# A change to a kernel

A Trainium2 kernel in Tile for eight cores. Each change is traced through the code before it is run; then its result is given, and at the end why.

## The inputs

From the reference program:

~~~python
kernel_name = 'mk_adaln_d1_jaxref_r8_ed7e6e'
~~~

The reference program's inputs, by name, type and shape, before any split over the cores:

~~~text
L0_attn_x: bfloat16 [16, 512, 128]
L0_attn_norm_g: bfloat16 [128]
L0_attn_norm_b: bfloat16 [128]
L0_attn_f_Win: bfloat16 [512, 128]
L0_attn_f_convw: bfloat16 [256, 1, 4]
L0_attn_f_convb: bfloat16 [256]
L0_attn_f_Wx: bfloat16 [40, 256]
L0_attn_f_Wdt: bfloat16 [256, 8]
L0_attn_f_bdt: bfloat16 [256]
L0_attn_f_Alog: bfloat16 [256, 16]
L0_attn_f_D: bfloat16 [256]
L0_attn_f_Wout: bfloat16 [128, 256]
L0_attn_b_Win: bfloat16 [512, 128]
L0_attn_b_convw: bfloat16 [256, 1, 4]
L0_attn_b_convb: bfloat16 [256]
L0_attn_b_Wx: bfloat16 [40, 256]
L0_attn_b_Wdt: bfloat16 [256, 8]
L0_attn_b_bdt: bfloat16 [256]
L0_attn_b_Alog: bfloat16 [256, 16]
L0_attn_b_D: bfloat16 [256]
L0_attn_b_Wout: bfloat16 [128, 256]
L0_ffn_gate_w: bfloat16 [128, 8]
L0_ffn_ew1: bfloat16 [8, 128, 256]
L0_ffn_ew2: bfloat16 [8, 128, 256]
L0_ffn_ew3: bfloat16 [8, 256, 128]
L0_ffn_sw1: bfloat16 [128, 256]
L0_ffn_sw2: bfloat16 [128, 256]
L0_ffn_sw3: bfloat16 [256, 128]
L0_c: bfloat16 [16, 128]
L0_wmod: bfloat16 [128, 768]
~~~

## The kernel

This version passes the check below.

~~~python
import concourse.bass as bass
import concourse.tile as tile
from concourse import mybir
F32 = mybir.dt.float32
BF = mybir.dt.bfloat16
ALU = mybir.AluOpType
ACT = mybir.ActivationFunctionType
ET = mybir.EngineType
PSUM = bass.MemoryType.PSUM
SH = ("core_a", "core_b", "hbm")
DIRS = ("f", "b")
LA = 12
NH = 3
def input_shard_spec():
    return {"L0_attn_x": (SH, None, None), "L0_c": (SH, None)}
def kernel(tc, ins, outs):
    with (
        tc.tile_pool(name="cst", bufs=1) as cst,
        tc.tile_pool(name="wk", bufs=2) as wk,
        tc.tile_pool(name="pb", bufs=3, space=PSUM) as pbp,
        tc.tile_pool(name="py", bufs=2, space=PSUM) as pyp,
        tc.tile_pool(name="pa", bufs=1, space=PSUM) as pap,
        tc.tile_pool(name="pm", bufs=2, space=PSUM) as pmp,
        tc.tile_pool(name="dr", bufs=1, space=bass.MemoryType.DRAM) as drp,
        tc.manual_schedule(engines={ET.Activation, ET.DVE, ET.Pool, ET.PE}),
    ):
        body(tc, ins, outs, cst, wk, pbp, pyp, pap, pmp, drp)
def body(tc, ins, outs, cst, wk, pbp, pyp, pap, pmp, drp):
    nc = tc.nc
    out = outs[0]
    nd = ins["L0_attn_x"]
    V, S, P, PE = nc.vector, nc.scalar, nc.gpsimd, nc.tensor
    def pm(dtype=F32, n=512):
        return pmp.tile([128, n], dtype, name="pm", tag="pm")
    def pb_(dtype=F32, n=512):
        return pbp.tile([128, n], dtype, name="pb", tag="pb")
    xs = [cst.tile([128, 4, 128], BF, name=f"xs{b}") for b in range(2)]
    def load_x(eng, b):
        eng.dma_start(xs[b][:].rearrange("p (c j) d -> p c j d", c=2), nd[b].rearrange("(c p j) d -> p c j d", c=2, p=128))
    cT = cst.tile([128, 2], BF, name="cT")
    nc.sync.dma_start(cT[:], ins["L0_c"][:, :].rearrange("b k -> k b"))
    load_x(nc.sync, 0)
    wmod = cst.tile([128, 768], BF, name="wmod")
    S.dma_start(wmod[:], ins["L0_wmod"][:, :])
    W = {}
    def load_w(eng, z):
        p = f"L0_attn_{z}_"
        w = W[z] = {}
        w["Win"] = cst.tile([128, 4, 128], BF, name=f"Win{z}")
        eng.dma_start(w["Win"][:], ins[p + "Win"][:, :].rearrange("(c e) d -> e c d", e=128))
        sm = w["sm"] = cst.tile([128, 2, 23], BF, name=f"sm{z}")
        eng.dma_start(sm[:, :, 0:4], ins[p + "convw"][:, :, :].rearrange("(h p) o j -> p h (o j)", p=128))
        eng.dma_start(sm[:, :, 4:5], ins[p + "convb"][:].rearrange("(h p o) -> p h o", p=128, o=1))
        w["Wx"] = cst.tile([40, 256], BF, name=f"Wx{z}")
        eng.dma_start(w["Wx"][:], ins[p + "Wx"][:, :])
        w["Wdt"] = cst.tile([128, 2, 8], BF, name=f"Wdt{z}")
        eng.dma_start(w["Wdt"][:], ins[p + "Wdt"][:, :].rearrange("(h p) r -> p h r", p=128))
        eng.dma_start(sm[:, :, 5:6], ins[p + "bdt"][:].rearrange("(h p o) -> p h o", p=128, o=1))
        eng.dma_start(sm[:, :, 6:7], ins[p + "D"][:].rearrange("(h p o) -> p h o", p=128, o=1))
        eng.dma_start(sm[:, :, 7:23], ins[p + "Alog"][:, :].rearrange("(h p) n -> p h n", p=128))
    ngb = cst.tile([128, 2], BF, name="ngb")
    load_w(nc.sync, "f")
    P.dma_start(ngb[:, 0:1], ins["L0_attn_norm_g"][:].rearrange("(p o) -> p o", o=1))
    P.dma_start(ngb[:, 1:2], ins["L0_attn_norm_b"][:].rearrange("(p o) -> p o", o=1))
    load_w(nc.sync, "b")
    load_x(nc.sync, 1)
    ones = cst.tile([128, 4], BF, name="ones")
    V.memset(ones[:], 1.0)
    one32 = cst.tile([128, 1], F32, name="one32")
    V.memset(one32[:], 1.0)
    idb = cst.tile([128, 128], BF, name="idb")
    idf = cst.tile([128, 128], F32, name="idf")
    def diag(o, i, n):
        P.affine_select(
            out=o, in_=i.unsqueeze(2).to_broadcast([128, n, 128]), pattern=[[0, n], [-1, 128]],
            base=0, channel_multiplier=1, compare_op=ALU.is_equal, fill=0.0)
    diag(idb[:].unsqueeze(1), ones[:, 0:1], 1)
    mhalf = cst.tile([128, 8], F32, name="mhalf")
    V.memset(mhalf[:], -0.5)
    ngf = cst.tile([128, 2], F32, name="ngf")
    xnT = [cst.tile([128, 518], BF, name=f"xnT{b}") for b in range(2)]
    for b in range(2):
        P.memset(xnT[b][:, 0:3], 0.0)
        P.memset(xnT[b][:, 515:518], 0.0)
    one_r = cst.tile([1, 128], BF, name="one_r")
    V.memset(one_r[:], 1.0)
    inc_r = cst.tile([1, 384], BF, name="inc_r")
    V.memset(inc_r[:], 0.0)
    V.memset(inc_r[:, 128:256], 1.0)
    sc = cst.tile([128, 2], F32, name="sc")
    S.activation(sc[:], mhalf[:, 0:2], ACT.Silu)
    S.activation(sc[:], cT[:], ACT.Silu)
    s2 = cst.tile([128, 2, 2], BF, name="s2")
    scb = [cst.tile([128, 2, 128], BF, name=f"scb{b}") for b in range(2)]
    mod = cst.tile([128, 2, 768], F32, name="mod")
    def mod_s():
        V.tensor_copy(s2[:, 0], sc[:])
        V.tensor_tensor(out=s2[:, 1], in0=sc[:], in1=s2[:, 0], op=ALU.subtract)
        for b in range(2):
            V.tensor_copy(scb[b][:], s2[:, :, b].unsqueeze(2).to_broadcast([128, 2, 128]))
    def mod_mm(b, q, pool=pm):
        ps = pool()
        PE.matmul(ps[:, 0:384], lhsT=one_r[:], rhs=inc_r[:], start=True, stop=False)
        for i in range(2):
            PE.matmul(ps[:, 0:384], lhsT=scb[b][:, i, :], rhs=wmod[:, q * 384:(q + 1) * 384], start=False, stop=(i == 1))
        S.activation(mod[:, b, q * 384:(q + 1) * 384], ps[:, 0:384], ACT.Copy)
    def M(b, i):
        return mod[:, b, i * 128:(i + 1) * 128]
    def bc4(b, i):
        return M(b, i).unsqueeze(1).to_broadcast([128, 4, 128])
    def gates():
        g = mod[:].rearrange("p b (i d) -> p b i d", i=6)[:, :, 2::3, :]
        sg = wk.tile([128, 2, 2, 128], F32, name="sg", tag="h2", bufs=1)
        ng = wk.tile([128, 2, 2, 128], F32, name="ng", tag="o1", bufs=1)
        V.tensor_scalar(out=sg[:], in0=g, scalar1=0.0, scalar2=2.0, op0=ALU.is_ge, op1=ALU.mult)
        V.tensor_scalar(out=ng[:], in0=g, scalar1=-1.0, scalar2=0.25, op0=ALU.mult, op1=ALU.max)
        V.tensor_tensor(out=ng[:], in0=ng[:], in1=g, op=ALU.max)
        V.scalar_tensor_tensor(out=g, in0=sg[:], scalar=-1.0, in1=ng[:], op0=ALU.add, op1=ALU.mult)
    def stats(src):
        st = wk.tile([128, 4, 6], F32, name="st")
        mv = wk.tile([128, 4, 2], F32, name="mv")
        rs = wk.tile([128, 4], F32, name="rs")
        for j in range(4):
            V.bn_stats(out=st[:, j, :], in_=src[:, j, :])
        for j in range(4):
            V.bn_aggr(out=mv[:, j, :], in_=st[:, j, :])
        V.tensor_scalar_add(rs[:], mv[:, :, 1], 1e-5)
        P.tensor_tensor(out=rs[:], in0=rs[:], in1=mhalf[:, 0:4], op=ALU.pow)
        return mv, rs
    def apply(dst, src, b, isc, ish, mv, rs):
        for j in range(4):
            V.scalar_tensor_tensor(out=dst[:, j, :], in0=src[:, j, :], scalar=mv[:, j, 0:1], in1=M(b, isc), op0=ALU.subtract, op1=ALU.mult)
        for j in range(4):
            V.scalar_tensor_tensor(out=dst[:, j, :], in0=dst[:, j, :], scalar=rs[:, j:j + 1], in1=M(b, ish), op0=ALU.mult, op1=ALU.add)
    xg = [cst.tile([128, 4, 128], F32, name=f"xg{b}") for b in range(2)]
    hs = {}
    sts = {}
    def norm1s(b):
        sts[b] = stats(xs[b])
    def norm1a(b):
        h = hs[b] = wk.tile([128, 4, 128], F32, name="h")
        apply(h, xs[b], b, 1, 0, *sts[b])
        sts[b] = stats(h)
    def norm2a(b):
        h = hs[b]
        xh = wk.tile([128, 4, 128], BF, name="xh", bufs=1)
        mv, rs = sts[b]
        for j in range(4):
            V.tensor_scalar(out=xh[:, j, :], in0=h[:, j, :], scalar1=mv[:, j, 0:1], scalar2=rs[:, j:j + 1], op0=ALU.subtract, op1=ALU.mult)
        sts[b, 0] = xh
    def norm2t(b):
        ps = sts[b, 1] = pm(BF)
        for j in range(4):
            PE.transpose(ps[:, j * 128:(j + 1) * 128], sts[b, 0][:, j, :], idb[:])
    def norm2b(b):
        S.activation(
            xnT[b][:, 3:515].rearrange("d (c p j) -> d c j p", c=2, j=2),
            sts[b, 1][:].rearrange("d (c j p) -> d c j p", c=2, j=2), ACT.Identity, scale=ngf[:, 0:1], bias=ngf[:, 1:2])
    def norm_x(b):
        V.tensor_tensor(out=xg[b][:], in0=hs[b][:], in1=bc4(b, 2), op=ALU.mult)
        V.tensor_tensor(out=xg[b][:], in0=xg[b][:], in1=xs[b][:], op=ALU.add)
    def prep_s(z):
        smf = W[z]["smf"] = cst.tile([128, 2, 23], F32, name=f"smf{z}")
        V.tensor_copy(smf[:, :, 0:5], W[z]["sm"][:, :, 0:5])
    def prep_s2(z):
        V.tensor_copy(W[z]["smf"][:, :, 5:23], W[z]["sm"][:, :, 5:23])
    def prep_d(z):
        w = W[z]
        for hf in range(2):
            dw = w["dw", hf] = wk.tile([128, 4, 128], BF, name="dw")
            diag(dw[:], w["smf"][:, hf, 0:4], 4)
    def prep_w(z):
        w = W[z]
        WT = w["WT"] = cst.tile([128, 2, 4, 128], BF, name=f"WT{z}")
        for hf in range(2):
            ps = pb_()
            for j in range(4):
                PE.matmul(ps[:, j * 128:(j + 1) * 128], lhsT=w["Win"][:, hf, :], rhs=w["dw", hf][:, j, :], start=True, stop=True)
            S.activation(WT[:, hf], ps[:].rearrange("p (j e) -> p j e", j=4), ACT.Copy)
    def prep_x(z):
        w = W[z]
        ps = pm(BF)
        for hf in range(2):
            PE.transpose(ps[:, hf * 40:(hf + 1) * 40], w["Wx"][:, hf * 128:(hf + 1) * 128], idb[0:40, 0:40])
        for hf in range(2):
            PE.transpose(ps[0:8, 128 + hf * 128:256 + hf * 128], w["Wdt"][:, hf, :], idb[:])
        WxT = w["WxT"] = cst.tile([128, 2, 40], BF, name=f"WxT{z}")
        WdT = w["WdT"] = cst.tile([8, 256], BF, name=f"WdT{z}")
        S.activation(WxT[:].rearrange("p h r -> p (h r)"), ps[:, 0:80], ACT.Copy)
        S.activation(WdT[:], ps[0:8, 128:384], ACT.Copy)
        ps = pm(BF)
        for hf in range(2):
            PE.transpose(ps[:, hf * 128:(hf + 1) * 128], w["Win"][:, 2 + hf, :], idb[:])
        WzT = w["WzT"] = cst.tile([128, 256], BF, name=f"WzT{z}")
        S.activation(WzT[:], ps[:, 0:256], ACT.Copy)
    def prep_D(z):
        dD = W[z]["dD"] = cst.tile([128, 2, 128], BF, name=f"dD{z}")
        diag(dD[:], W[z]["smf"][:, :, 6], 2)
    def prep_wout(z):
        w = W[z]
        Wout = cst.tile([128, 256], BF, name=f"Wout{z}")
        nc.sync.dma_start(Wout[:], ins[f"L0_attn_{z}_Wout"][:, :])
        ps = pm(BF)
        for hf in range(2):
            PE.transpose(ps[:, hf * 128:(hf + 1) * 128], Wout[:, hf * 128:(hf + 1) * 128], idb[:])
        WoT = cst.tile([128, 256], BF, name=f"WoT{z}")
        S.activation(WoT[:], ps[:, 0:256], ACT.Copy)
        w["WoG"] = [cst.tile([128, 2, 128], BF, name=f"WoG{z}{b}") for b in range(2)]
        for b in range(2):
            P.tensor_tensor(out=w["WoG"][b][:], in0=WoT[:].rearrange("p (h d) -> p h d", h=2),
                            in1=M(b, 2).unsqueeze(1).to_broadcast([128, 2, 128]), op=ALU.mult)
    u = [[cst.tile([128, 2, 512], BF, name=f"u{b}{zi}") for zi in range(2)] for b in range(2)]
    zs = [[cst.tile([128, 2, 512], BF, name=f"zs{b}{zi}") for zi in range(2)] for b in range(2)]
    def in_u(b, zi, hf, pool=pm):
        w = W[DIRS[zi]]
        ps = pool()
        for j in range(4):
            s = j if zi == 0 else 6 - j
            PE.matmul(ps[:], lhsT=w["WT"][:, hf, j, :], rhs=xnT[b][:, s:s + 512], start=(j == 0), stop=(j == 3))
        S.activation(u[b][zi][:, hf], ps[:], ACT.Silu, bias=w["smf"][:, hf, 4:5])
    def in_z(b, zi, hf, pool=pm):
        w = W[DIRS[zi]]
        ps = pool()
        PE.matmul(ps[:], lhsT=w["WzT"][:, hf * 128:(hf + 1) * 128], rhs=xnT[b][:, 3:515], start=True, stop=True)
        S.activation(zs[b][zi][:, hf], ps[:], ACT.Silu)
    dts = {}
    Bg = {}
    Cg = {}
    Cbt = {}
    xds = {}
    A = [cst.tile([128, 2, 16], F32, name=f"A{zi}") for zi in range(2)]
    cdr = drp.tile([2, 2, 16, 512], BF, name="cdr")
    def xproj(b, zi):
        w = W[DIRS[zi]]
        uu = u[b][zi]
        ps = pm()
        for hf in range(2):
            PE.matmul(ps[0:40, :], lhsT=w["WxT"][:, hf, :], rhs=uu[:, hf, :], start=(hf == 0), stop=(hf == 1))
        xds[b, zi, 1] = ps
        ps = xds[b, zi, 2] = pm()
        for tt in range(4):
            for hf in range(2):
                PE.matmul(ps[:, tt * 32:(tt + 1) * 32], lhsT=uu[:, hf, tt * 128:(tt + 1) * 128],
                          rhs=w["WxT"][:, hf, 8:40], start=(hf == 0), stop=(hf == 1))
    def xproj_e(b, zi):
        xd = xds[b, zi] = wk.tile([40, 512], BF, name="xd")
        V.tensor_copy(xd[:], xds[b, zi, 1][0:40, :])
        nc.sync.dma_start(cdr[zi, b], xd[24:40, :])
        ps = xds[b, zi, 2]
        pv = ps[:, 0:128].rearrange("p (t n) -> p t n", t=4)
        bg = Bg[b, zi] = wk.tile([128, 4, 4, 4], BF, name="Bg")
        V.tensor_copy(bg[:].rearrange("p g t n -> p t g n"), pv[:, :, 0:16].rearrange("p t (g n) -> p t g n", g=4))
        cg = Cg[b, zi] = wk.tile([128, 4, 4], BF, name="Cg")
        V.tensor_copy(cg[:], pv[:, :, 16::4])
    def load_C(b, zi, g):
        Cb = Cbt[b, zi, g] = cst.tile([128, 3, 512], BF, name="Cb", tag="Cb", bufs=5)
        nc.sync.dma_start(Cb[:], cdr[zi, b, 4 * g + 1:4 * g + 4].unsqueeze(0).to_broadcast([128, 3, 512]))
    def dtproj(b, zi, hf):
        w = W[DIRS[zi]]
        if hf == 0:
            dts[b, zi] = cst.tile([128, 2, 512], F32, name="dt", tag="dt", bufs=3)
        ps = pm()
        PE.matmul(ps[:], lhsT=w["WdT"][:, hf * 128:(hf + 1) * 128], rhs=xds[b, zi][0:8, :], start=True, stop=True)
        S.activation(dts[b, zi][:, hf], ps[:], ACT.Softplus, bias=w["smf"][:, hf, 5:6])
    dgt = {}
    dgc = {}
    duT = {}
    pys = {}
    a_t = {}
    b_t = {}
    hh_t = {}
    units = [(0, 0, 0), (0, 0, 1), (0, 1, 0), (0, 1, 1), (1, 0, 0), (1, 0, 1), (1, 1, 0), (1, 1, 1)]
    zdr = drp.tile([5, 128, 128, 16], BF, name="zdr")
    def zero_diag():
        zt = cst.tile([128, 128, 16], BF, name="dgt", tag="dgt", bufs=6)
        V.memset(zt[:], 0.0)
        for g in range(5):
            nc.sync.dma_start(zdr[g], zt[:])
    def diag_bc(b, zi, g):
        t = cst.tile([128, 128, 16], BF, name="dgt", tag="dgt", bufs=6)
        src = (Bg[b, zi][:, g] if g < 4 else Cg[b, zi][:]).rearrange("p t n -> p (t n)")
        if (b, zi) == (0, 0):
            tv = t[:].rearrange("p e r -> p (e r)").rearrange("p (r e) -> p r e", r=16)
            diag(tv, src, 16)
            dgt[b, zi, g] = lambda tt, q, tv=tv: tv[:, tt * 4 + q, :]
        else:
            dgt[b, zi, g] = lambda tt, q, t=t: t[:, :, tt * 4 + q]
            base = zdr[g]
            dd = bass.AP(tensor=base.tensor, offset=base.offset, ap=[[129 * 16, 128], [1, 16]])
            nc.sync.dma_start(dd, src)
            nc.sync.dma_start(t[:], zdr[g])
    def prep_unit(ui):
        b, zi, hf = units[ui]
        du = duT[ui, 0] = wk.tile([128, 512], BF, name="du", bufs=1)
        V.tensor_tensor(out=du[:], in0=dts[b, zi][:, hf], in1=u[b][zi][:, hf], op=ALU.mult)
    def prep_unit_t(ui):
        du = duT[ui, 0]
        ps = pm(BF)
        for tt in range(4):
            PE.transpose(ps[:, tt * 128:(tt + 1) * 128], du[:, tt * 128:(tt + 1) * 128], idb[:])
        duT[ui] = wk.tile([128, 512], BF, name="duT")
        S.activation(duT[ui][:], ps[:], ACT.Copy)
    def emit_a(k):
        ui, n = divmod(k, 16)
        b, zi, hf = units[ui]
        a_t[k] = cst.tile([128, 512], BF, name="a", tag="a", bufs=14)
        S.activation(a_t[k][:], dts[b, zi][:, hf], ACT.Exp, scale=A[zi][:, hf, n:n + 1])
    def loc(k):
        ui, n = divmod(k, 16)
        return (ui, n, *units[ui], *divmod(n, 4))
    def pb_mm(k):
        ui, n, b, zi, hf, g, q = loc(k)
        pb = b_t[k] = pb_()
        for tt in range(4):
            PE.matmul(pb[:, tt * 128:(tt + 1) * 128], lhsT=duT[ui][:, tt * 128:(tt + 1) * 128], rhs=dgt[b, zi, g](tt, q), start=True, stop=True)
    def scan(k):
        ui, n, b, zi, hf, g, q = loc(k)
        if q == 0:
            hh_t[ui, g, 0] = wk.tile([128, 512], BF, name="hq")
            dst = hh_t[ui, g, 0][:]
        else:
            if q == 1:
                hh_t[ui, g] = wk.tile([128, 3, 512], BF, name="hh", bufs=NH)
            dst = hh_t[ui, g][:, q - 1, :]
        a, pb = a_t[k], b_t[k]
        if zi == 0:
            V.tensor_tensor_scan(out=dst, data0=a[:], data1=pb[:], initial=0.0, op0=ALU.mult, op1=ALU.add)
        else:
            V.tensor_tensor_scan(out=dst[:, ::-1], data0=a[:, ::-1], data1=pb[:, ::-1], initial=0.0, op0=ALU.mult, op1=ALU.add)
    def c_trans(k):
        ui, n, b, zi, hf, g, q = loc(k)
        if n == 0:
            pys[ui] = pyp.tile([128, 512], F32, name="py")
            PE.matmul(pys[ui][:], lhsT=W[DIRS[zi]]["dD"][:, hf, :], rhs=u[b][zi][:, hf], start=True, stop=False, skip_group_check=True)
        ps = pm(BF)
        for tt in range(4):
            PE.transpose(ps[:, tt * 128:(tt + 1) * 128], hh_t[ui, g, 0][:, tt * 128:(tt + 1) * 128], idb[:])
        hqT = hh_t[ui, g, 1] = wk.tile([128, 512], BF, name="hqT")
        S.activation(hqT[:], ps[:], ACT.Copy)
    def c_mm(k):
        ui, n, b, zi, hf, g, q = loc(k)
        hqT = hh_t[ui, g, 1]
        for tt in range(4):
            PE.matmul(pys[ui][:, tt * 128:(tt + 1) * 128], lhsT=hqT[:, tt * 128:(tt + 1) * 128], rhs=dgt[b, zi, 4](tt, g), start=False, stop=False, skip_group_check=True)
    def h_c(k):
        ui, n, b, zi, hf, g, q = loc(k)
        hc = hh_t[ui, g, 2] = wk.tile([128, 3, 512], BF, name="hc")
        eng = V if k == 127 else P
        eng.tensor_tensor(out=hc[:], in0=hh_t[ui, g][:], in1=Cbt[b, zi, g][:], op=ALU.mult)
    def n_sum(k):
        ui, n, b, zi, hf, g, q = loc(k)
        for i in range(3):
            PE.matmul(pys[ui][:], lhsT=idb[:], rhs=hh_t[ui, g, 2][:, i, :], start=False, stop=(g == 3 and i == 2), skip_group_check=True)
    def fin_unit(ui):
        b, zi, hf = units[ui]
        V.tensor_tensor(out=zs[b][zi][:, hf], in0=zs[b][zi][:, hf], in1=pys[ui][:], op=ALU.mult)
    x1 = [cst.tile([128, 4, 128], F32, name=f"x1{b}") for b in range(2)]
    acc_bf = [cst.tile([128, 4, 128], BF, name=f"acc{b}") for b in range(2)]
    hT = cst.tile([128, 512], BF, name="hT")
    lT = cst.tile([128, 512], BF, name="lT")
    wg = cst.tile([128, 4, 8], F32, name="wg")
    xsT = cst.tile([128, 8, 512], BF, name="xsT")
    gw = cst.tile([128, 8], BF, name="gw")
    w1 = cst.tile([128, 9, 256], BF, name="w1")
    w2 = cst.tile([128, 9, 256], BF, name="w2")
    w3 = cst.tile([128, 9, 2, 128], BF, name="w3")
    h2s = {}
    ex = {}
    def load_moe():
        e = nc.sync
        e.dma_start(gw[:], ins["L0_ffn_gate_w"][:, :])
        e.dma_start(w1[:, 8, :], ins["L0_ffn_sw1"][:, :])
        e.dma_start(w2[:, 8, :], ins["L0_ffn_sw2"][:, :])
        e.dma_start(w3[:, 8, :, :], ins["L0_ffn_sw3"][:, :].rearrange("(k h) d -> h k d", h=128))
        e.dma_start(w1[:, 0:8, :], ins["L0_ffn_ew1"][:, :, :].rearrange("e d h -> d e h"))
        e.dma_start(w2[:, 0:8, :], ins["L0_ffn_ew2"][:, :, :].rearrange("e d h -> d e h"))
        for kk in range(2):
            e.dma_start(w3[:, 0:8, kk, :], ins["L0_ffn_ew3"][:, kk * 128:(kk + 1) * 128, :].rearrange("e h d -> h e d"))
    def outproj(b):
        ps = pm()
        for j in range(4):
            c, jj = divmod(j, 2)
            for zi, z in enumerate(DIRS):
                for hf in range(2):
                    PE.matmul(ps[:, j * 128:(j + 1) * 128], lhsT=zs[b][zi][:, hf, c * 256 + jj:(c + 1) * 256:2], rhs=W[z]["WoG"][b][:, hf, :],
                              start=(zi == 0 and hf == 0), stop=(zi == 1 and hf == 1))
        sts[b, 3] = ps
    def add_x1(b):
        ps = sts[b, 3]
        V.tensor_tensor(out=x1[b][:], in0=xg[b][:], in1=ps[:].rearrange("p (j d) -> p j d", j=4), op=ALU.add)
    def norm3s(b):
        sts[b] = stats(x1[b])
    def norm3a(b):
        h2 = h2s[b] = wk.tile([128, 4, 128], F32, name="h2", bufs=1)
        apply(h2, x1[b], b, 4, 3, *sts[b])
        h2b = h2s[b, 1] = wk.tile([128, 4, 128], BF, name="h2b", bufs=1)
        P.tensor_copy(h2b[:], h2[:])
    def norm3t(b):
        ps = sts[b, 1] = pm()
        for j in range(4):
            PE.transpose(ps[:, j * 128:(j + 1) * 128], h2s[b][:, j, :], idf[:])
    def norm3b(b):
        S.activation(hT[:], sts[b, 1][:], ACT.Copy)
    def norm3c(b):
        V.tensor_tensor(out=lT[:], in0=sts[b, 1][:], in1=hT[:], op=ALU.subtract)
    def norm3d(b):
        lgp = sts[b, 2] = pm()
        for j in range(4):
            PE.matmul(lgp[:, j * 8:(j + 1) * 8], lhsT=hT[:, j * 128:(j + 1) * 128], rhs=gw[:], start=True, stop=False)
            PE.matmul(lgp[:, j * 8:(j + 1) * 8], lhsT=lT[:, j * 128:(j + 1) * 128], rhs=gw[:], start=False, stop=True)
    def gating_a(b):
        lg = sts["lg"] = wk.tile([128, 4, 8], F32, name="lg", bufs=1)
        V.tensor_copy(lg[:].rearrange("p j e -> p (j e)"), sts[b, 2][:, 0:32])
        mx = sts["mx"] = wk.tile([128, 4, 8], F32, name="mx", bufs=1)
        for j in range(4):
            V.max(out=mx[:, j, :], in_=lg[:, j, :])
        th = sts["th"] = wk.tile([128, 4], F32, name="th", bufs=1)
        V.tensor_tensor(out=th[:], in0=mx[:, :, 0], in1=mx[:, :, 1], op=ALU.subtract)
        S.activation(th[:], th[:], ACT.Tanh, scale=0.5)
    def gating_b(b):
        lg, mx, th = sts["lg"], sts["mx"], sts["th"]
        p2 = wk.tile([128, 4], F32, name="p2", bufs=1)
        m1 = wk.tile([128, 4, 8], F32, name="m1", bufs=1)
        m2 = wk.tile([128, 4, 8], F32, name="m2", bufs=1)
        b8 = lambda t: t.unsqueeze(2).to_broadcast([128, 4, 8])
        V.tensor_tensor(out=m1[:], in0=lg[:], in1=b8(mx[:, :, 0]), op=ALU.is_ge)
        V.tensor_tensor(out=m2[:], in0=lg[:], in1=b8(mx[:, :, 1]), op=ALU.is_ge)
        V.tensor_scalar(out=p2[:], in0=th[:], scalar1=-0.5, scalar2=0.5, op0=ALU.mult, op1=ALU.add)
        V.tensor_tensor(out=m1[:], in0=m1[:], in1=b8(th[:]), op=ALU.mult)
        V.tensor_tensor(out=m2[:], in0=m2[:], in1=b8(p2[:]), op=ALU.mult)
        V.tensor_tensor(out=wg[:], in0=m1[:], in1=m2[:], op=ALU.add)
    def route_d(b, j):
        dg = h2s[b, 2, j] = wk.tile([128, 8, 128], BF, name="dgw")
        diag(dg[:], wg[:, j, :], 8)
    def route(b, j, e4, last):
        dg = h2s[b, 2, j]
        ps = pb_() if last else pm()
        for e in range(4):
            PE.matmul(ps[:, e * 128:(e + 1) * 128], lhsT=h2s[b, 1][:, j, :], rhs=dg[:, e4 * 4 + e, :], start=True, stop=True)
        o, i = xsT[:, e4 * 4:e4 * 4 + 4, j * 128:(j + 1) * 128], ps[:].rearrange("p (e t) -> p e t", e=4)
        if last and e4:
            V.tensor_copy(o, i)
        else:
            S.activation(o, i, ACT.Copy)
    def expert_a(b, ei, hf, last):
        e = (8, 0, 1, 2, 3, 4, 5, 6, 7)[ei]
        if ei == 0 and hf == 0:
            ex["acc"] = pap.tile([128, 512], F32, name="pa")
        gx = hT[:] if e == 8 else xsT[:, e]
        p1 = pb_() if last else pm()
        PE.matmul(p1[:], lhsT=w1[:, e, hf * 128:(hf + 1) * 128], rhs=hT[:], start=True, stop=True)
        p2 = pm()
        PE.matmul(p2[:], lhsT=w2[:, e, hf * 128:(hf + 1) * 128], rhs=gx, start=True, stop=True)
        sl = wk.tile([128, 512], BF, name="sl", bufs=4)
        S.activation(sl[:], p1[:], ACT.Silu)
        x2 = p2
        if not last:
            x2 = wk.tile([128, 512], BF, name="x2", bufs=4)
            S.activation(x2[:], p2[:], ACT.Copy)
        ex[ei, hf] = sl, x2
    def expert_b(b, ei, hf):
        e = (8, 0, 1, 2, 3, 4, 5, 6, 7)[ei]
        sl, x2 = ex[ei, hf]
        pr = wk.tile([128, 512], BF, name="pr", bufs=3)
        V.tensor_tensor(out=pr[:], in0=sl[:], in1=x2[:], op=ALU.mult)
        ex[ei, hf, 1] = pr
    def expert_c(b, ei, hf):
        e = (8, 0, 1, 2, 3, 4, 5, 6, 7)[ei]
        pr = ex[ei, hf, 1]
        for j in range(4):
            PE.matmul(ex["acc"][:, j * 128:(j + 1) * 128], lhsT=pr[:, j * 128:(j + 1) * 128], rhs=w3[:, e, hf, :],
                      start=(ei == 0 and j == 0 and hf == 0), stop=(ei == 8 and hf == 1), skip_group_check=True)
    def finish(b):
        o1 = wk.tile([128, 4, 128], F32, name="o1", bufs=1)
        V.tensor_tensor(out=o1[:], in0=bc4(b, 5), in1=ex["acc"][:].rearrange("p (j d) -> p j d", j=4), op=ALU.mult)
        V.tensor_tensor(out=acc_bf[b][:], in0=o1[:], in1=x1[b][:], op=ALU.add)
    def gather(b):
        every = cst.tile([128, 8, 512], BF, name="every", tag="every", bufs=1)
        with tc.collective(replica_groups=[list(range(8))], shared_outs=[every[:]], sems=1) as cc:
            (recv,) = cc.sems
            cc.remote_dma_broadcast_einops(every[:], acc_bf[b][:].rearrange("p j d -> p (j d)"), remote_sem=recv, repeat="R p f -> S p R f")
            cc.wait_inc(recv, 16, acquire=[every[:]])
        for c in range(2):
            (nc.sync, nc.scalar)[c].dma_start(
                out=out[:, :, :].rearrange("(r b) (c p j) d -> b c p r (j d)", b=2, c=2, p=128)[b, c],
                in_=every[:].rearrange("p r (c f) -> c p r f", c=2)[c])
    norm1s(0)
    mod_s()
    mod_mm(0, 0, pb_)
    prep_s("f")
    prep_d("f")
    prep_x("f")
    norm1a(0)
    prep_w("f")
    V.tensor_copy(ngf[:], ngb[:])
    prep_s2("f")
    norm2a(0)
    norm2t(0)
    norm2b(0)
    prep_s("b")
    prep_s2("b")
    prep_d("b")
    in_u(0, 0, 0, pb_)
    in_u(0, 0, 1, pb_)
    prep_x("b")
    prep_w("b")
    norm1s(1)
    xproj(0, 0)
    xproj_e(0, 0)
    for g in range(4):
        load_C(0, 0, g)
    prep_D("f")
    prep_D("b")
    in_u(0, 1, 0, pb_)
    in_u(0, 1, 1, pb_)
    diag_bc(0, 0, 0)
    diag_bc(0, 0, 1)
    diag_bc(0, 0, 4)
    dtproj(0, 0, 0)
    dtproj(0, 0, 1)
    prep_unit(0)
    xproj(0, 1)
    prep_unit_t(0)
    xproj_e(0, 1)
    dtproj(0, 1, 0)
    dtproj(0, 1, 1)
    for zi, z in enumerate(DIRS):
        S.activation(A[zi][:], W[z]["smf"][:, :, 7:23], ACT.Exp)
        V.tensor_scalar(out=A[zi][:], in0=A[zi][:], scalar1=-1.0, scalar2=None, op0=ALU.mult)
    side = {}
    hold = set()
    def at(k, f, *a):
        side.setdefault(k, []).append(lambda: f(*a))
    at(0, zero_diag)
    at(2, load_moe)
    at(3, diag_bc, 0, 0, 2)
    at(6, mod_mm, 1, 0)
    at(7, diag_bc, 0, 0, 3)
    at(7, mod_mm, 0, 1)
    at(8, mod_mm, 1, 1)
    at(10, norm1a, 1)
    at(12, gates)
    at(15, norm2a, 1)
    at(17, norm2t, 1)
    at(18, norm2b, 1)
    for i, (zi, hf) in enumerate([(0, 0), (0, 1), (1, 0), (1, 1)]):
        at(20 + i // 2, in_z, 0, zi, hf)
        at(22 + i // 2, in_u, 1, zi, hf)
        at(24 + i // 2, in_z, 1, zi, hf)
    hold.update((20, 21, 22, 23, 24, 25))
    at(27, prep_wout, "f")
    at(28, norm_x, 0)
    at(29, prep_wout, "b")
    at(30, norm_x, 1)
    at(31, lambda: diag(idf[:].unsqueeze(1), one32[:, 0:1], 1))
    at(38, xproj, 1, 0)
    at(39, xproj_e, 1, 0)
    at(40, xproj, 1, 1)
    at(41, xproj_e, 1, 1)
    for i, (zi, hf) in enumerate([(0, 0), (0, 1), (1, 0), (1, 1)]):
        at(43 + i // 2, dtproj, 1, zi, hf)
    hold.update((43, 44))
    for ui in range(1, 8):
        b, zi, hf = units[ui]
        at(ui * 16 - 6, prep_unit, ui)
        at(ui * 16 - 4, prep_unit_t, ui)
        at(ui * 16 + 8, fin_unit, ui - 1)
        if hf == 0:
            for g in range(4):
                at(ui * 16 - 12 + 4 * g, load_C, b, zi, g)
                at(ui * 16 - 12 + 4 * g, diag_bc, b, zi, g)
                if g == 0:
                    at(ui * 16 - 11, diag_bc, b, zi, 4)
    at(73, outproj, 0)
    at(74, add_x1, 0)
    at(74, norm3s, 0)
    at(78, norm3a, 0)
    at(81, norm3t, 0)
    at(82, norm3b, 0)
    at(84, norm3c, 0)
    at(85, norm3d, 0)
    at(86, gating_a, 0)
    at(88, gating_b, 0)
    for j in range(4):
        at(88 + 2 * j, route_d, 0, j)
        for e4 in range(2):
            at(91 + 2 * j + e4, route, 0, j, e4, False)
    for i in range(18):
        ei, hf = divmod(i, 2)
        c, r = divmod(i, 6)
        k = (99, 109, 118)[c] + r
        if c < 2:
            hold.add(k)
        at(k, expert_a, 0, ei, hf, False)
        at(k + 3, expert_b, 0, ei, hf)
        at(k + 4, expert_c, 0, ei, hf)
    at(129, finish, 0)
    at(129, gather, 0)
    ka = 0
    while ka < 3:
        emit_a(ka)
        ka += 1
    pb_mm(0)
    pb_mm(1)
    for k in range(133):
        if k not in hold:
            for _ in range(2):
                if ka < min(128, k + LA + 1):
                    emit_a(ka)
                    ka += 1
        if k + 2 < 128:
            pb_mm(k + 2)
        if k < 128:
            scan(k)
            if k % 4 == 3:
                h_c(k)
        if k >= 1 and (k - 1) % 4 == 0 and k - 1 < 128:
            c_trans(k - 1)
        if k >= 4 and (k - 4) % 4 == 0 and k - 4 < 128:
            c_mm(k - 4)
        kk = k - (6 if k < 122 else 5)
        if kk >= 0 and kk % 4 == 3 and kk < 123:
            n_sum(kk)
        for f in side.get(k, ()):
            f()
    n_sum(123)
    n_sum(127)
    fin_unit(7)
    outproj(1)
    add_x1(1)
    norm3s(1)
    norm3a(1)
    norm3t(1)
    norm3b(1)
    norm3c(1)
    norm3d(1)
    gating_a(1)
    gating_b(1)
    for j in range(4):
        route_d(1, j)
        route(1, j, 0, True)
        route(1, j, 1, True)
    for i in range(20):
        if i < 18:
            expert_a(1, i // 2, i % 2, True)
        if 1 <= i < 19:
            expert_b(1, (i - 1) // 2, (i - 1) % 2)
        if i >= 2:
            expert_c(1, (i - 2) // 2, (i - 2) % 2)
    finish(1)
    gather(1)
~~~

## The check

Each version is built for the chip and then run in the instruction-level simulator with its race detector on. The run must end, and the outputs must be finite and agree with the reference within bounds. A version can fail by a data race, a semaphore race, a deadlock, NaN or inf, wrong values, a read of memory that it has not written, or a refusal by the build. The simulator fills memory that was never written with NaN and refuses most reads of bytes that still belong to an earlier tile. Tile gives a tile its slot at its first write; tiles of one tag take their slots in the order in which the code first writes them, while other ready work may be reordered; a deadlock over slots is found when the kernel is built.

## Change 1, to the kernel above

~~~diff
--- before.py
+++ after.py
@@ -43,13 +43,19 @@
     wmod = cst.tile([128, 768], BF, name="wmod")
     S.dma_start(wmod[:], ins["L0_wmod"][:, :])
     W = {}
-    def load_w(eng, z):
+    def load_win(eng, z):
         p = f"L0_attn_{z}_"
         w = W[z] = {}
         w["Win"] = cst.tile([128, 4, 128], BF, name=f"Win{z}")
         eng.dma_start(w["Win"][:], ins[p + "Win"][:, :].rearrange("(c e) d -> e c d", e=128))
         sm = w["sm"] = cst.tile([128, 2, 23], BF, name=f"sm{z}")
         eng.dma_start(sm[:, :, 0:4], ins[p + "convw"][:, :, :].rearrange("(h p) o j -> p h (o j)", p=128))
+    def load_w(eng, z, skip):
+        if not skip:
+            load_win(eng, z)
+        p = f"L0_attn_{z}_"
+        w = W[z]
+        sm = w["sm"]
         eng.dma_start(sm[:, :, 4:5], ins[p + "convb"][:].rearrange("(h p o) -> p h o", p=128, o=1))
         w["Wx"] = cst.tile([40, 256], BF, name=f"Wx{z}")
         eng.dma_start(w["Wx"][:], ins[p + "Wx"][:, :])
@@ -59,10 +65,9 @@
         eng.dma_start(sm[:, :, 6:7], ins[p + "D"][:].rearrange("(h p o) -> p h o", p=128, o=1))
         eng.dma_start(sm[:, :, 7:23], ins[p + "Alog"][:, :].rearrange("(h p) n -> p h n", p=128))
     ngb = cst.tile([128, 2], BF, name="ngb")
-    load_w(nc.sync, "f")
+    load_w(nc.sync, "f", 0)
     P.dma_start(ngb[:, 0:1], ins["L0_attn_norm_g"][:].rearrange("(p o) -> p o", o=1))
     P.dma_start(ngb[:, 1:2], ins["L0_attn_norm_b"][:].rearrange("(p o) -> p o", o=1))
-    load_w(nc.sync, "b")
     load_x(nc.sync, 1)
     ones = cst.tile([128, 4], BF, name="ones")
     V.memset(ones[:], 1.0)
@@ -90,6 +95,8 @@
     sc = cst.tile([128, 2], F32, name="sc")
     S.activation(sc[:], mhalf[:, 0:2], ACT.Silu)
     S.activation(sc[:], cT[:], ACT.Silu)
+    load_win(S, "b")
+    load_w(nc.sync, "b", 1)
     s2 = cst.tile([128, 2, 2], BF, name="s2")
     scb = [cst.tile([128, 2, 128], BF, name=f"scb{b}") for b in range(2)]
     mod = cst.tile([128, 2, 768], F32, name="mod")
@@ -157,8 +164,8 @@
             xnT[b][:, 3:515].rearrange("d (c p j) -> d c j p", c=2, j=2),
             sts[b, 1][:].rearrange("d (c j p) -> d c j p", c=2, j=2), ACT.Identity, scale=ngf[:, 0:1], bias=ngf[:, 1:2])
     def norm_x(b):
-        V.tensor_tensor(out=xg[b][:], in0=hs[b][:], in1=bc4(b, 2), op=ALU.mult)
-        V.tensor_tensor(out=xg[b][:], in0=xg[b][:], in1=xs[b][:], op=ALU.add)
+        P.tensor_tensor(out=xg[b][:], in0=hs[b][:], in1=bc4(b, 2), op=ALU.mult)
+        P.tensor_tensor(out=xg[b][:], in0=xg[b][:], in1=xs[b][:], op=ALU.add)
     def prep_s(z):
         smf = W[z]["smf"] = cst.tile([128, 2, 23], F32, name=f"smf{z}")
         V.tensor_copy(smf[:, :, 0:5], W[z]["sm"][:, :, 0:5])
@@ -292,7 +299,7 @@
     def prep_unit(ui):
         b, zi, hf = units[ui]
         du = duT[ui, 0] = wk.tile([128, 512], BF, name="du", bufs=1)
-        V.tensor_tensor(out=du[:], in0=dts[b, zi][:, hf], in1=u[b][zi][:, hf], op=ALU.mult)
+        (P if ui else V).tensor_tensor(out=du[:], in0=dts[b, zi][:, hf], in1=u[b][zi][:, hf], op=ALU.mult)
     def prep_unit_t(ui):
         du = duT[ui, 0]
         ps = pm(BF)
@@ -429,47 +436,52 @@
         V.tensor_tensor(out=m1[:], in0=m1[:], in1=b8(th[:]), op=ALU.mult)
         V.tensor_tensor(out=m2[:], in0=m2[:], in1=b8(p2[:]), op=ALU.mult)
         V.tensor_tensor(out=wg[:], in0=m1[:], in1=m2[:], op=ALU.add)
-    def route_d(b, j):
+    def route_d(b, j, eng=None):
         dg = h2s[b, 2, j] = wk.tile([128, 8, 128], BF, name="dgw")
-        diag(dg[:], wg[:, j, :], 8)
-    def route(b, j, e4, last):
+        if eng is None:
+            diag(dg[:], wg[:, j, :], 8)
+        else:
+            eng.tensor_tensor(out=dg[:], in0=idb[:].unsqueeze(1).to_broadcast([128, 8, 128]),
+                              in1=wg[:, j, :].unsqueeze(2).to_broadcast([128, 8, 128]), op=ALU.mult)
+    def route(b, j, e4, pool, eng):
         dg = h2s[b, 2, j]
-        ps = pb_() if last else pm()
+        ps = pool()
         for e in range(4):
             PE.matmul(ps[:, e * 128:(e + 1) * 128], lhsT=h2s[b, 1][:, j, :], rhs=dg[:, e4 * 4 + e, :], start=True, stop=True)
         o, i = xsT[:, e4 * 4:e4 * 4 + 4, j * 128:(j + 1) * 128], ps[:].rearrange("p (e t) -> p e t", e=4)
-        if last and e4:
+        if eng is V:
             V.tensor_copy(o, i)
         else:
             S.activation(o, i, ACT.Copy)
-    def expert_a(b, ei, hf, last):
-        e = (8, 0, 1, 2, 3, 4, 5, 6, 7)[ei]
-        if ei == 0 and hf == 0:
+    def ex_1(e, hf, dst, pool):
+        p1 = pool()
+        PE.matmul(p1[:], lhsT=w1[:, e, hf * 128:(hf + 1) * 128], rhs=hT[:], start=True, stop=True)
+        S.activation(dst, p1[:], ACT.Silu)
+    def ex_2(e, hf, dst, pool):
+        p2 = pool()
+        PE.matmul(p2[:], lhsT=w2[:, e, hf * 128:(hf + 1) * 128], rhs=hT[:] if e == 8 else xsT[:, e], start=True, stop=True)
+        if dst is None:
+            return p2[:]
+        S.activation(dst, p2[:], ACT.Copy)
+        return dst
+    def ex_3(e, hf, pr):
+        first, last = (e, hf) == (8, 0), (e, hf) == (7, 1)
+        if first:
             ex["acc"] = pap.tile([128, 512], F32, name="pa")
-        gx = hT[:] if e == 8 else xsT[:, e]
-        p1 = pb_() if last else pm()
-        PE.matmul(p1[:], lhsT=w1[:, e, hf * 128:(hf + 1) * 128], rhs=hT[:], start=True, stop=True)
-        p2 = pm()
-        PE.matmul(p2[:], lhsT=w2[:, e, hf * 128:(hf + 1) * 128], rhs=gx, start=True, stop=True)
-        sl = wk.tile([128, 512], BF, name="sl", bufs=4)
-        S.activation(sl[:], p1[:], ACT.Silu)
-        x2 = p2
-        if not last:
-            x2 = wk.tile([128, 512], BF, name="x2", bufs=4)
-            S.activation(x2[:], p2[:], ACT.Copy)
-        ex[ei, hf] = sl, x2
-    def expert_b(b, ei, hf):
-        e = (8, 0, 1, 2, 3, 4, 5, 6, 7)[ei]
-        sl, x2 = ex[ei, hf]
-        pr = wk.tile([128, 512], BF, name="pr", bufs=3)
-        V.tensor_tensor(out=pr[:], in0=sl[:], in1=x2[:], op=ALU.mult)
-        ex[ei, hf, 1] = pr
-    def expert_c(b, ei, hf):
-        e = (8, 0, 1, 2, 3, 4, 5, 6, 7)[ei]
-        pr = ex[ei, hf, 1]
         for j in range(4):
             PE.matmul(ex["acc"][:, j * 128:(j + 1) * 128], lhsT=pr[:, j * 128:(j + 1) * 128], rhs=w3[:, e, hf, :],
-                      start=(ei == 0 and j == 0 and hf == 0), stop=(ei == 8 and hf == 1), skip_group_check=True)
+                      start=(first and j == 0), stop=last, skip_group_check=True)
+    def moe0_a(e, hf):
+        if hf == 0:
+            ex["sl", e] = wk.tile([128, 2, 512], BF, name="sl", bufs=3)
+            ex["x2", e] = wk.tile([128, 2, 512], BF, name="x2")
+        ex_1(e, hf, ex["sl", e][:, hf], pm)
+        ex_2(e, hf, ex["x2", e][:, hf], pm)
+    def moe0_b(e):
+        P.tensor_tensor(out=ex["sl", e][:], in0=ex["sl", e][:], in1=ex["x2", e][:], op=ALU.mult)
+    def moe0_c(e):
+        for hf in range(2):
+            ex_3(e, hf, ex["sl", e][:, hf])
     def finish(b):
         o1 = wk.tile([128, 4, 128], F32, name="o1", bufs=1)
         V.tensor_tensor(out=o1[:], in0=bc4(b, 5), in1=ex["acc"][:].rearrange("p (j d) -> p j d", j=4), op=ALU.mult)
@@ -484,8 +496,8 @@
             (nc.sync, nc.scalar)[c].dma_start(
                 out=out[:, :, :].rearrange("(r b) (c p j) d -> b c p r (j d)", b=2, c=2, p=128)[b, c],
                 in_=every[:].rearrange("p r (c f) -> c p r f", c=2)[c])
+    mod_s()
     norm1s(0)
-    mod_s()
     mod_mm(0, 0, pb_)
     prep_s("f")
     prep_d("f")
@@ -494,72 +506,85 @@
     prep_w("f")
     V.tensor_copy(ngf[:], ngb[:])
     prep_s2("f")
+    S.activation(A[0][:], W["f"]["smf"][:, :, 7:23], ACT.Exp)
+    S.activation(sc[:], sc[:], ACT.Silu)
     norm2a(0)
     norm2t(0)
     norm2b(0)
+    in_u(0, 0, 0, pb_)
+    in_u(0, 0, 1, pb_)
+    V.tensor_scalar(out=A[0][:], in0=A[0][:], scalar1=-1.0, scalar2=None, op0=ALU.mult)
     prep_s("b")
     prep_s2("b")
+    norm1s(1)
+    prep_D("f")
     prep_d("b")
-    in_u(0, 0, 0, pb_)
-    in_u(0, 0, 1, pb_)
-    prep_x("b")
-    prep_w("b")
-    norm1s(1)
+    mod_mm(1, 0)
+    norm1a(1)
     xproj(0, 0)
     xproj_e(0, 0)
     for g in range(4):
         load_C(0, 0, g)
-    prep_D("f")
-    prep_D("b")
-    in_u(0, 1, 0, pb_)
-    in_u(0, 1, 1, pb_)
+    prep_w("b")
     diag_bc(0, 0, 0)
-    diag_bc(0, 0, 1)
-    diag_bc(0, 0, 4)
+    norm2a(1)
     dtproj(0, 0, 0)
     dtproj(0, 0, 1)
     prep_unit(0)
-    xproj(0, 1)
     prep_unit_t(0)
-    xproj_e(0, 1)
-    dtproj(0, 1, 0)
-    dtproj(0, 1, 1)
-    for zi, z in enumerate(DIRS):
-        S.activation(A[zi][:], W[z]["smf"][:, :, 7:23], ACT.Exp)
-        V.tensor_scalar(out=A[zi][:], in0=A[zi][:], scalar1=-1.0, scalar2=None, op0=ALU.mult)
+    norm2t(1)
+    norm2b(1)
+    diag_bc(0, 0, 4)
+    diag_bc(0, 0, 1)
+    prep_D("b")
     side = {}
     hold = set()
     def at(k, f, *a):
         side.setdefault(k, []).append(lambda: f(*a))
+    def hat(k, f, *a):
+        at(k, f, *a)
+        hold.add(k)
+    def A_b():
+        S.activation(A[1][:], W["b"]["smf"][:, :, 7:23], ACT.Exp)
+    def A_bn():
+        V.tensor_scalar(out=A[1][:], in0=A[1][:], scalar1=-1.0, scalar2=None, op0=ALU.mult)
     at(0, zero_diag)
     at(2, load_moe)
     at(3, diag_bc, 0, 0, 2)
-    at(6, mod_mm, 1, 0)
+    at(5, prep_x, "b")
+    at(6, mod_mm, 0, 1)
     at(7, diag_bc, 0, 0, 3)
-    at(7, mod_mm, 0, 1)
-    at(8, mod_mm, 1, 1)
-    at(10, norm1a, 1)
-    at(12, gates)
-    at(15, norm2a, 1)
-    at(17, norm2t, 1)
-    at(18, norm2b, 1)
-    for i, (zi, hf) in enumerate([(0, 0), (0, 1), (1, 0), (1, 1)]):
-        at(20 + i // 2, in_z, 0, zi, hf)
-        at(22 + i // 2, in_u, 1, zi, hf)
-        at(24 + i // 2, in_z, 1, zi, hf)
-    hold.update((20, 21, 22, 23, 24, 25))
+    at(7, mod_mm, 1, 1)
+    at(8, A_b)
+    at(10, A_bn)
+    hat(10, in_u, 0, 1, 0)
+    hat(10, in_u, 0, 1, 1)
+    hat(11, in_z, 0, 0, 0)
+    hat(11, in_z, 0, 0, 1)
+    hat(12, in_u, 1, 0, 0)
+    hat(12, in_u, 1, 0, 1)
+    hat(13, in_u, 1, 1, 0)
+    hat(13, in_u, 1, 1, 1)
+    at(14, xproj, 0, 1)
+    at(15, xproj_e, 0, 1)
+    at(16, xproj, 1, 0)
+    at(17, xproj_e, 1, 0)
+    hat(18, dtproj, 0, 1, 0)
+    hat(18, dtproj, 0, 1, 1)
+    hat(19, dtproj, 1, 0, 0)
+    hat(19, dtproj, 1, 0, 1)
+    at(24, gates)
     at(27, prep_wout, "f")
     at(28, norm_x, 0)
     at(29, prep_wout, "b")
     at(30, norm_x, 1)
     at(31, lambda: diag(idf[:].unsqueeze(1), one32[:, 0:1], 1))
-    at(38, xproj, 1, 0)
-    at(39, xproj_e, 1, 0)
-    at(40, xproj, 1, 1)
-    at(41, xproj_e, 1, 1)
-    for i, (zi, hf) in enumerate([(0, 0), (0, 1), (1, 0), (1, 1)]):
-        at(43 + i // 2, dtproj, 1, zi, hf)
-    hold.update((43, 44))
+    for i, (b, zi, hf) in enumerate([(0, 1, 0), (0, 1, 1), (1, 0, 0), (1, 0, 1), (1, 1, 0), (1, 1, 1)]):
+        hat(36 + i // 2, in_z, b, zi, hf)
+    at(44, xproj, 1, 1)
+    at(45, xproj_e, 1, 1)
+    hat(52, dtproj, 1, 1, 0)
+    hat(52, dtproj, 1, 1, 1)
     for ui in range(1, 8):
         b, zi, hf = units[ui]
         at(ui * 16 - 6, prep_unit, ui)
@@ -584,16 +609,15 @@
     for j in range(4):
         at(88 + 2 * j, route_d, 0, j)
         for e4 in range(2):
-            at(91 + 2 * j + e4, route, 0, j, e4, False)
+            at(91 + 2 * j + e4, route, 0, j, e4, pm, S)
     for i in range(18):
-        ei, hf = divmod(i, 2)
+        e, hf = (8, 0, 1, 2, 3, 4, 5, 6, 7)[i // 2], i % 2
         c, r = divmod(i, 6)
-        k = (99, 109, 118)[c] + r
-        if c < 2:
-            hold.add(k)
-        at(k, expert_a, 0, ei, hf, False)
-        at(k + 3, expert_b, 0, ei, hf)
-        at(k + 4, expert_c, 0, ei, hf)
+        k = (99, 109, 117)[c] + r
+        (hat if c < 2 else at)(k, moe0_a, e, hf)
+        if hf:
+            at(k + 1, moe0_b, e)
+            at(k + 5, moe0_c, e)
     at(129, finish, 0)
     at(129, gather, 0)
     ka = 0
@@ -633,19 +657,59 @@
     norm3t(1)
     norm3b(1)
     norm3c(1)
+    EX = [(e, hf) for e in (8, 0, 1, 2, 3, 4, 5, 6, 7) for hf in range(2)]
+    sl = {}
+    def tail_1(i):
+        if i < 14:
+            sl[i] = cst.tile([128, 512], BF, name="a", tag="a", bufs=14)[:]
+        else:
+            if i % 2 == 0:
+                sl["t"] = wk.tile([128, 2, 512], BF, name="sl", bufs=3)
+            sl[i] = sl["t"][:, i % 2]
+        ex_1(*EX[i], sl[i], pb_)
+    tail_1(0)
+    tail_1(1)
     norm3d(1)
     gating_a(1)
+    p2 = {}
+    p2[0] = ex_2(*EX[0], None, pm)
+    p2[1] = ex_2(*EX[1], None, pm)
+    for i in range(2, 6):
+        tail_1(i)
     gating_b(1)
-    for j in range(4):
-        route_d(1, j)
-        route(1, j, 0, True)
-        route(1, j, 1, True)
-    for i in range(20):
+    def tail_p(i):
+        V.tensor_tensor(out=sl[i], in0=sl[i], in1=p2[i], op=ALU.mult)
+    route_d(1, 0)
+    route_d(1, 1, V)
+    tail_p(0)
+    tail_p(1)
+    for i in range(6, 8):
+        tail_1(i)
+    ex_3(*EX[0], sl[0])
+    ex_3(*EX[1], sl[1])
+    for j in (1, 0, 3, 2):
+        if j == 3:
+            tail_1(8)
+            tail_1(9)
+        route(1, j, 0, pm, S)
+        route(1, j, 1, pm, V)
+        if j < 2:
+            route_d(1, j + 2, V if j else None)
+    for i in range(10, 14):
+        tail_1(i)
+    def py_():
+        return pyp.tile([128, 512], F32, name="py")
+    for i in range(2, 20):
         if i < 18:
-            expert_a(1, i // 2, i % 2, True)
-        if 1 <= i < 19:
-            expert_b(1, (i - 1) // 2, (i - 1) % 2)
-        if i >= 2:
-            expert_c(1, (i - 2) // 2, (i - 2) % 2)
+            if i + 12 < 18:
+                tail_1(i + 12)
+            if i % 2:
+                p2[i] = ex_2(*EX[i], None, pm)
+            else:
+                p2[i] = ex_2(*EX[i], wk.tile([128, 2, 512], BF, name="x2")[:, 0], py_)
+        if 3 <= i < 19:
+            tail_p(i - 1)
+        if i >= 4:
+            ex_3(*EX[i - 2], sl[i - 2])
     finish(1)
     gather(1)
~~~

### Trace

1. Hunks in the diff's order.
 - `load_w` is split. `load_win(S, "b")` now loads `Win` and convw on the ACT queue; the rest of "b" goes on sync after `load_x(nc.sync, 1)`.
 - `norm_x` moves to P, and so does `prep_unit` for ui above 0.
 - `route_d` gains an engine form. `route` takes pool and engine.
 - The expert code becomes `ex_1`, `ex_2`, `ex_3` and `moe0_*`, with "sl" [128,2,512] x3, "x2" [128,2,512] x2, and "pr" gone.
 - The prologue is reordered: block 1's norm chain and A[0] move before the loop, and `sc` gets an in-place Silu.
 - The side schedule and holds change.
 - The tail is rewritten and reuses tags "a", "sl", "x2", "py", pm and pb.

2. Loads. `load_w(nc.sync, "b", 1)` reads `W[z]` and `w["sm"]`; `load_win(S, "b")` stands one line above it and creates both. The sm columns 0:4 and 4:23 come from two queues, on disjoint bytes. `prep_s("b")` reads 0:5 later in the code, so both writers are recorded before it. The ACT-queue DMA is HWDGE without a cast, which is legal.

3. Is `S.activation(sc[:], sc[:], ACT.Silu)` destructive? The readers of `sc` are the two lines in `mod_s`, now the first call after the definitions. `mod_mm` reads `scb`, not `sc`. Later `mod_mm` calls therefore see the original values, and the changed `sc` is dead.

4. Prologue values.
 - `A[0]` reads smf 7:23 after `prep_s2("f")` and is negated before `emit_a(0)`.
 - `norm1a(1)` needs mod columns 0 and 1 of block 1; `mod_mm(1, 0)` precedes it.
 - Tags st, mv and rs have two slots. The four sets are norm1s(0), norm1a(0), norm1s(1), norm1a(1). The third reuses the first, read by `apply` already. The fourth reuses the second, read by `norm2a(0)` already.
 - xh has one slot, and `norm2t(0)` precedes `norm2a(1)`.
 - `prep_w("b")` follows `prep_d("b")`, whose two dw slots were freed by `prep_w("f")`.

5. Does `emit_a` stay ahead of `scan`, and behind its data?
 - ka is 3 at the start, 5 after k=0, 21 after k=8 and 22 after k=9. Holds 10 to 13 keep 22. After k=17 it is 30, and holds 18 and 19 keep 30.
 - k=20 emits 30 and 31; k=21 emits 32, the first that needs dts[0,1] and A[1]. `dtproj(0,1)` is at 18, `A_b` at 8 and `A_bn` at 10.
 - After 36 to 38 ka is 48. Through 99 to 104 it is 111; through 109 to 114 it is 119. `scan(k)` always finds its `a_t`.
 - `dt` has three slots. The fourth tile at 52 needs dts[0,0], last read by `emit_a(31)` and `prep_unit(1)`.

6. Other names before use.
 - `prep_x("b")` at 5 supplies WxT, WdT and WzT for xproj(0,1) at 14, dtproj at 18 and in_z at 36.
 - zs[0][0] is written at 11, and `fin_unit(0)` reads at 24. zs[0][1] is written at 36, `fin_unit(2)` at 56.
 - u[0][1] is written at 10 and u[1] at 12 and 13, ahead of xproj at 14, 16 and 44.
 - `gates` at 24 follows mod_mm at 6 and 7 and precedes `prep_wout` at 27 and `norm_x` at 28.

7. Bg, Cg and xd have two slots. xproj_e(1,0) at 17 needs Bg[0,0], last read by diag_bc at 7. xproj_e(1,1) at 45 needs Bg[0,1], last read by diag_bc(0,1,3) at 32. xd's readers are earlier in both cases.
 The dgt order is now 0, 4, 1, zt, 2, 3. At 20 and 21 two slots are needed, and zt and (0,0,0) (last used by pb_mm(19) at k=17) are free. Even if the tile at 21 took (0,0,4)'s slot, its last reader is c_mm(28) at k=32; pb_mm(36) comes at 34, so no cycle forms.

8. Can pm (two slots) deadlock? xproj takes both slots until xproj_e.
 - At k=17, c_trans(16) is coded before xproj_e(1,0). PE waits for DVE's copies. DVE has only scan(17) in front, whose pb came at k=15 and whose `a` was emitted long before. It proceeds and frees the slots.
 - At k=44, xproj(1,1) is followed by prep_unit_t(3), then c_trans(44) at 45, all before xproj_e(1,1). PE stalls in prep_unit_t, and ACT stalls behind its copy. DVE needs scan(45): pb(45) was issued at k=43 and a(45) by k=35. Its hh slot needs h_c(35), and P's prep_unit(3) at 42 needs only prep_unit_t(2) at 28. DVE reaches the copies, so the wait ends.

9. Block 0 experts. The first expert is at 99 and 100, product at 101, ex_3 at 105. The fourth sl tile, at 109, wants the first slot, free since 105. In the last chunk the tiles at 117, 119 and 121 want those released at 115, 117 and 119; at 117 and 119 the release was registered earlier in the side list. x2's third tile at 103 follows the product at 101. The last ex_3 is at 127, and finish at 129. `moe0_b` reads SBUF only, which matters because the Trainium skill's PSUM page bars GpSimd from PSUM; `norm_x` and `prep_unit` also stay in SBUF.

10. Accumulation. `ex_3` sets start only at (8,0), j=0, which clears the bank's bits. j=1 to 3 then overwrite and later matmuls add, as that PSUM page states. In both blocks (8,0) is issued first, with no other group in the pa bank.

11. Tail.
 - Tag "a" holds sl 0 to 13, exactly 14; sl 14 to 17 take two of three "sl" tiles.
 - p2[0] and p2[1] hold both pm slots until `tail_p(0)` and `tail_p(1)`. Between them are only pb users and SBUF work.
 - dgw has two slots, written in order 0, 1, 3, 2. Tile 3 follows route j=1. Were it given tile 0's slot, PE's route j=0 would still run: its pm slots are evacuated by ACT and by a DVE copy coded before `route_d(1, 3, V)`.
 - The idb-times-wg form gives wg[p,e] on the diagonal and 0 elsewhere, as affine_select does.
 - In the loop, i=2 makes p2[2] in x2 via py, i=3 makes p2[3] in pm, then tail_p(2). i=4 runs ex_3(2), and i=19 runs ex_3(17). x2 and pm are each freed one trip after writing. pys[6] and pys[7] are finished before py is reused. `tail_p` has one PSUM input at most.
 - xsT is fully routed before i=2 reads it.

12. SBUF: sl grows by 2 KiB, x2 is unchanged at 4 KiB, pr drops 3 KiB. The total falls.

13. Weighing: no fault was found. The riskiest new access is the pm triple at k=44, closed because `scan(45)` depends on nothing after `prep_unit_t(3)`. The forecast is that the version passes.

Verdict before the run: it passes the check (chance of passing: 86 in 100).

### Result

The version passed the check.

## Why change 1 passed

A near version deadlocked:

~~~text
concourse.bass_interp.DeadlockException: Deadlock detected!
Tile dgw_2867 (needed by I-2868, InstTensorScalarAffineSelect from kernel.py::79) is waiting for a slot of tag 'dgw' (without tag= or offset=, a tile's tag is its name) of pool 'wk' (bufs=2); all of that tag's slots are held by dgw_2863, dgw_2865.
If the tiles on a line above must be live at the same time, raise bufs= for their tag or give some of them another tag.
Core 0, ins I-2870, InstTensorTensor from kernel.py::444 deadlocked waiting for instruction I-2868, InstTensorScalarAffineSelect from kernel.py::79 to start in instruction I-2870
[cut]
~~~

From that version to this one:

~~~diff
--- before.py
+++ after.py
@@ -678,17 +678,22 @@
         tail_1(i)
     gating_b(1)
-    for j in range(4):
-        route_d(1, j, None if j % 2 == 0 else V)
     def tail_p(i):
         V.tensor_tensor(out=sl[i], in0=sl[i], in1=p2[i], op=ALU.mult)
+    route_d(1, 0)
+    route_d(1, 1, V)
     tail_p(0)
     tail_p(1)
-    for i in range(6, 10):
+    for i in range(6, 8):
         tail_1(i)
     ex_3(*EX[0], sl[0])
     ex_3(*EX[1], sl[1])
-    for j in range(4):
+    for j in (1, 0, 3, 2):
+        if j == 3:
+            tail_1(8)
+            tail_1(9)
         route(1, j, 0, pm, S)
         route(1, j, 1, pm, V)
+        if j < 2:
+            route_d(1, j + 2, V if j else None)
     for i in range(10, 14):
         tail_1(i)
~~~

The tight place is the tail's `dgw` tag: two slots, four `route_d` tiles. The near version ran all four `route_d` calls before `tail_p(0)`, with odd `j` on V. Tiles 0 and 1 took both slots. Tile 2, `dgw_2867`, is first written by I-2868, the `affine_select` of `diag` on P, and needed one back; tile 3 is first written by I-2870, the `eng.tensor_tensor` of `route_d` on V, which waited for I-2868 to start, as the message says. Because I-2870 sat on V ahead of `tail_p(0)` and `tail_p(1)`, V could not form those products. `ex_3(*EX[0], sl[0])` and `ex_3(*EX[1], sl[1])` on PE needed them and stood ahead of every `route`, the only readers that free `dgw`. The same two products also free the pm slots of `p2[0]` and `p2[1]`, which `route` needs. That closes the cycle; the message, as cut here, prints only the slot and I-2870's wait, and the rest is read from the code.

This version fills just two tiles with `route_d(1, 0)` and `route_d(1, 1, V)`, then runs `tail_p`. `route_d(1, j + 2, V if j else None)` comes only after `route(1, j, ...)`, so a slot's readers are coded ahead of the next writer. With `(1, 0, 3, 2)` V writes tile 3 after route 1, and P writes tile 2 after route 0.

The rule, from the code and message: a first write that waits for a slot, or for its turn behind an earlier first write of its tag, must not precede, on its in-order engine, work the releasing reader needs. The earlier kernel was safe because each `route_d(1, j)` was followed by both its routes.

On a chip. No chip run of this version is shown, and a pass in the simulator leaves that open.

The trace in hindsight. The forecast was right. Step 11 decided it: it notes that `p2[0]` and `p2[1]` hold both pm slots until `tail_p`, takes the `dgw` order 0, 1, 3, 2, and follows V's `route_d(1, 3, V)` to its releasing routes. Step 13 ranks the pm use at k=44 as riskiest; the near version's run shows another order of the tail deadlocking, a risk that step 13 does not weigh. One detail of step 1 is false: `A[0]` does not move before the loop, because the earlier kernel already computed both `A` tiles there; `A[0]` only moves earlier in the prologue, and it is `A[1]` that moves, into the loop (`A_b` at 8, `A_bn` at 10). Steps 4 and 5 use the right places, so nothing rests on the slip. The recounts agree: ka 22 after k=9, 48 through the holds at 36 to 38, 14 "a" tiles, sl up 2 KiB, pr down 3 KiB. The pass settles the doubts over pm at k=17 and k=44 and the `dgw` slot choice, for the build and simulator.

To carry over. When writers of a two-slot tag are hoisted or spread over engines, check what stands behind each waiting writer on its queue, and whether the reader that frees the slot needs it.
